# A change to a kernel

A Trainium2 kernel in raw Bass. Each change is traced through the code before it is run; then its result is given, and at the end why.

## The inputs

From the reference program:

~~~python
kernel_name = 'mk_adaln_d2_jaxref_r8_5ba522'
~~~

The reference program's inputs, by name, type and shape:

~~~text
L0_attn_x: float32 [2, 1024, 128]
L0_attn_w_qkv: float32 [384, 128]
L0_attn_b_qkv: float32 [384]
L0_attn_w_lepe: float32 [128, 1, 3]
L0_attn_b_lepe: float32 [128]
L0_ffn_wqkv: float32 [2, 128, 1536]
L0_ffn_q_scale: float32 [2, 64]
L0_ffn_k_scale: float32 [2, 64]
L0_ffn_wo: float32 [2, 512, 128]
L0_ffn_ln_g: float32 [2, 128]
L0_ffn_ln_b: float32 [2, 128]
L0_ffn_w1: float32 [2, 128, 682]
L0_ffn_b1: float32 [2, 682]
L0_ffn_w2: float32 [2, 341, 128]
L0_ffn_b2: float32 [2, 128]
L0_c: float32 [2, 128]
L0_wmod: float32 [128, 768]
L1_attn_Wq: float32 [128, 128]
L1_attn_bq: float32 [128]
L1_attn_Wk: float32 [128, 128]
L1_attn_bk: float32 [128]
L1_attn_Wv: float32 [128, 128]
L1_attn_bv: float32 [128]
L1_attn_gamma: float32 [128]
L1_attn_beta: float32 [128]
L1_ffn_Wg: float32 [4, 128, 4]
L1_ffn_bg: float32 [4, 4]
L1_ffn_W1: float32 [4, 128, 512]
L1_ffn_b1: float32 [4, 512]
L1_ffn_W2: float32 [4, 512, 128]
L1_ffn_b2: float32 [4, 128]
L1_c: float32 [2, 128]
L1_wmod: float32 [128, 768]
~~~

## The kernel

This version passes the check below. Parts that the changes do not touch are left out, as marked.

~~~python
from contextlib import ExitStack, contextmanager
import numpy as np
import concourse.bass as bass
import concourse.mybir as mybir
F32 = mybir.dt.float32
BF16 = mybir.dt.bfloat16
F32R = mybir.dt.float32r
ALU = mybir.AluOpType
ACT = mybir.ActivationFunctionType
AX = mybir.AxisListType
P = 128
BATCH, SEQ, DIM = 2, 1024, 128
TOK = BATCH * SEQ
CHUNK = 512
CHUNKS = TOK // CHUNK
TILES = TOK // P
SEQ_TILES = SEQ // P
EPS = 1e-5
HEADS, HEAD_DIM = 16, 8
GROUP = 4
GROUPS = HEADS // GROUP
# ... lines 22 to 44 left out
def shape_constants():
# ... lines 46 to 73 left out
    scale = (base[None, :] ** power[:, None]).astype(f)
# ... lines 75 to 78 left out
    c["xpos"] = np.stack([(cos * scale).T[i], (sin * scale).T[i] * sign,
                          (cos / scale).T[i], (sin / scale).T[i] * sign], 1).astype(f)
# ... lines 81 to 92 left out
    before = nc.snapshot_sems()
# ... lines 94 to 96 left out
@contextmanager
def rearmed(nc, *names):
    with scope(nc):
        yield sems(nc, *names)
def prologue(nc, k, A):
    PARTS = 6
    c_in, w_in, ident_in, loaded, silu, mods, exps, chain, ones_made, pads_stored = sems(
        nc, "c_loaded", "wmod_loaded", "identity_loaded", "residents_loaded", "silu_ready", "mod_ready", "exp_ready",
        "mod_chain", "ones_made", "pad_rows_stored")
    ctx = ExitStack()
    with ctx:
        w = ctx.enter_context(nc.sbuf_tensor("wmod", [P, 2, PARTS * DIM], F32))
        e = ctx.enter_context(nc.sbuf_tensor("silu_tmp", [P, 4], F32))
        s = ctx.enter_context(nc.sbuf_tensor("silu_c", [P, 4], F32))
        t = ctx.enter_context(nc.sbuf_tensor("gate_tmp", [P, 2, 2, BATCH], F32))
        ones = ctx.enter_context(nc.sbuf_tensor("pad_ones", [P, SEQ], F32))
        ps = k.psum[:, 0, 0:2 * PARTS * BATCH].rearrange("p (l m b) -> p l m b", l=2, b=BATCH)
        block = ctx.enter_context(nc.Block())
        @block.sync
        def _(sp):
            sp.dma_start(k.c[:, :], A["c"]).then_inc(c_in, 16)
            for l in range(2):
                sp.dma_start(w[:, l, :], A[f"wmod{l}"]).then_inc(w_in, 16)
            sp.dma_start(k.ident[:, :], A["identity"]).then_inc(ident_in, 16)
            sp.dma_start(k.ones_mean[:, :], A["ones_mean"]).then_inc(loaded, 16)
            sp.wait_ge(ones_made, 1)
            for which in range(2):
                for b in range(BATCH):
                    sp.dma_start(k.parts[which, b, :, SPLIT_ROWS:HEAD_ROWS, :], ones[:, :]).then_inc(pads_stored, 16)
            sp.wait_ge(loaded, 32)
            sp.wait_ge(pads_stored, 16 * 2 * BATCH)
        @block.gpsimd
        def _(pool):
            pool.memset(ones[:, :], 1.0).then_inc(ones_made, 1)
        @block.scalar
        def _(act):
            act.dma_start(k.x[:, :], A["x"]).then_inc(loaded, 16)
            act.wait_ge(c_in, 16)
            act.activation(e[:, :], k.c[:, :], ACT.Exp, scale=-1.0).then_inc(exps, 1)
        @block.tensor
        def _(pe):
            pe.wait_ge(w_in, 32)
            pe.wait_ge(silu, 1)
            for l in range(2):
                for m in range(PARTS):
                    last = pe.matmul(ps[:, l, m, :], w[:, l, m * DIM:(m + 1) * DIM],
                                     s[:, l * BATCH:(l + 1) * BATCH], start=True, stop=True)
            last.then_inc(mods, 1)
        @block.vector
        def _(dve):
            n = [0]
            def link(ins):
                n[0] += 1
# ... lines 150 to 155 stand in the diff
            dve.tensor_tensor(s[:, :], k.c[:, :], e[:, :], ALU.mult).then_inc(silu, 1)
            dve.wait_ge(mods, 1)
            link(dve.tensor_copy(k.mod[:, :, :, :], ps))
            link(dve.tensor_scalar(k.mod[:, :, 1::3, :], k.mod[:, :, 1::3, :], 1.0, None, ALU.add))
            link(dve.tensor_scalar(t[:, :, :, :], k.mod[:, :, 2::3, :], 0.0, 2.0, ALU.is_ge, ALU.mult))
            link(dve.tensor_scalar(t[:, :, :, :], t[:, :, :, :], -1.0, None, ALU.add))
            link(dve.tensor_tensor(k.mod[:, :, 2::3, :], k.mod[:, :, 2::3, :], t[:, :, :, :], ALU.mult))
            link(dve.tensor_scalar(k.mod[:, :, 2::3, :], k.mod[:, :, 2::3, :], 0.25, None, ALU.max))
            link(dve.tensor_tensor(k.mod[:, :, 2::3, :], k.mod[:, :, 2::3, :], t[:, :, :, :], ALU.mult))
            dve.wait_ge(ident_in, 16)
            dve.tensor_copy(k.ident_bf[:, :], k.ident[:, :])
LN_SEMS = ("mean", "centred", "squared", "var", "rooted", "inverse", "spread", "scaled", "shifted")
def layer_norm(nc, k, tag, src, dst, scale, shift, residual=None, names=sems):
    mean, centred, squared, var, rooted, inverse, spread, scaled, shifted = names(nc, *(f"{tag}_{n}" for n in LN_SEMS))
    ctx = ExitStack()
    with ctx:
        d = ctx.enter_context(nc.sbuf_tensor(f"{tag}_centred_x", [P, TOK], F32))
        sq = ctx.enter_context(nc.sbuf_tensor(f"{tag}_square", [P, TOK], F32))
        dev = ctx.enter_context(nc.sbuf_tensor(f"{tag}_deviation", [P, TILES], F32))
        inv = ctx.enter_context(nc.sbuf_tensor(f"{tag}_inverse", [P, TILES], F32))
        at = [slice(c * CHUNK, (c + 1) * CHUNK) for c in range(CHUNKS)]
        tiles = [slice(4 * c, 4 * c + 4) for c in range(CHUNKS)]
        var_bank = [k.psum[:, 4 + c % 2, 4 * c:4 * c + 4] for c in range(CHUNKS)]
        spread_bank = [k.psum[:, i, :] for i in (6, 7, 0, 1)]
        block = ctx.enter_context(nc.Block())
        @block.tensor
        def _(pe):
            for c in range(CHUNKS):
                pe.matmul(k.psum[:, c, :], k.ones_mean[:, :], src[:, at[c]], start=True, stop=True).then_inc(mean, 1)
            def variance(c):
                pe.wait_ge(squared, c + 1)
                if c >= 2:
                    pe.wait_ge(rooted, c - 1)
                for t in range(4):
                    i = 4 * c + t
                    last = pe.matmul(var_bank[c][:, t:t + 1], sq[:, i * P:(i + 1) * P], k.ones_mean[:, 0:1],
                                     start=True, stop=True)
                last.then_inc(var, 1)
            def spread_inverse(c):
                pe.wait_ge(inverse, c + 1)
                for t in range(4):
                    i = 4 * c + t
                    last = pe.matmul(spread_bank[c][:, t * P:(t + 1) * P], inv[:, i:i + 1].broadcast_to([P, P]),
                                     k.ident[:, :], start=True, stop=True)
                last.then_inc(spread, 1)
            for c in range(CHUNKS + 1):
                if c < CHUNKS:
                    variance(c)
                if c:
                    spread_inverse(c - 1)
        @block.scalar
        def _(act):
# ... lines 208 to 226 left out
        def _(dve):
# ... lines 228 to 233 left out
            def rescale(c):
                dve.wait_ge(spread, c + 1)
                dve.scalar_tensor_tensor(d[:, at[c]], d[:, at[c]], scale(c * CHUNK // SEQ), spread_bank[c],
# ... lines 237 to 253 left out
class OperandRing:
# ... lines 255 to 260 left out
    def load(self, sp, unit):
        r, heads = unit % RING, slice(unit % GROUPS * GROUP, (unit % GROUPS + 1) * GROUP)
        for which, tile in enumerate((self.q[r], self.k[r])):
            sp.dma_start(tile[:, :].bitcast(F32), self.parts[which, unit // GROUPS, heads].rearrange("h x t -> (h x) t"))\
              .then_inc(self.loaded[r], 16)
def project_heads(nc, k, tag, h, A, rotary, operands):
# ... lines 267 to 273 left out
    with ctx:
        def sb(name, shape, dt=F32):
            return ctx.enter_context(nc.sbuf_tensor(f"{tag}_{name}", shape, dt))
# ... lines 277 to 356 left out
        def _(act):
# ... lines 358 to 360 left out
            def exp_low(s):
                act.wait_ge(floored, s + 1)
                act.activation(tmp[:, s, :], tmp[:, s, :], ACT.Exp).then_inc(exped, 1)
# ... lines 364 to 402 left out
            def times_sin(s):
                dve.wait_ge(swapped, s + 1)
                dve.wait_ge(cosined, s + 1)
                dve.tensor_tensor(val[:, s, :], bank[2 + s % 2], sin[:, pos(s)], ALU.mult).then_inc(swap_drained, 1)
            def lo(s):
                dve.wait_ge(hi_done, s + 1)
                low_part(dve, of(part[1], s), val[:, s, :], of(part[0], s)).then_inc(lo_done, 1)
            for s in range(NU + 4):
                if rotary and s < NU:
                    ramps(s)
                if rotary and 1 <= s < NU + 1:
                    times_cos(s - 1)
                if rotary and 2 <= s < NU + 2:
                    times_sin(s - 2)
                if s >= 4:
                    lo(s - 4)
                if not rotary and s % 2 == 1 and s < NU:
                    c = s // 2
                    dve.wait_ge(v_done, c + 1)
                    dve.tensor_tensor(same[:, cols[c]], vraw[:, cols[c]], vraw[:, cols[c]], ALU.is_equal)\
                       .then_inc(sined, 1)
                    dve.memset(k.v_ch[:, cols[c]], 0.0).then_inc(sined, 1)
                    dve.wait_ge(sined, 2 * c + 2)
                    dve.copy_predicated(k.v_ch[:, cols[c]], same[:, cols[c]].bitcast(mybir.dt.uint32),
                                        vraw[:, cols[c]]).then_inc(v_clean, 1)
        @block.gpsimd
        def _(pool):
            def feature_sum(s):
                pool.wait_ge(exped, s + 1)
                pool.wait_ge(drained, s + 1)
                pool.tensor_tensor(val[:, s, :], val[:, s, :], tmp[:, s, :], ALU.add).then_inc(feature, 1)
            def rotary_sum(s):
                pool.wait_ge(swap_drained, s + 1)
                pool.tensor_tensor(val[:, s, :], val[:, s, :], tmp[:, s, :], ALU.add).then_inc(operand, 1)
            if rotary:
                for s in range(NU + 2):
                    if s < NU:
                        feature_sum(s)
                    if s >= 2:
                        rotary_sum(s - 2)
def attention(nc, k, tag, scale, causal, operands, pool_aside=None):
    (hm_ready, ring_ready, ring_free, st_ready, exp_done, pv_done,
     v_staged, v_ready0, masked, evacuated, hi_done, rec_done, tri_loaded) = sems(
        nc, *(f"{tag}_{n}" for n in (
            "max_parts_ready", "ring_filled",
            "ring_drained", "scores_ready", "exp_done", "values_added", "v_staged", "v_cleared",
            "diagonal_masked", "sums_evacuated", "max_hi_done", "reciprocal_ready",
            "triangle_loaded")))
    (z_stored,) = sems(nc, f"{tag}_z_stored")
    m_rows = sems(nc, *(f"{tag}_max_rows_loaded{half}" for half in range(2)))
    STEPS = 2 * SEQ_TILES
    MAXES = GROUP * SEQ_TILES
# ... lines 455 to 461 stand in the diff
            return ctx.enter_context(nc.sbuf_tensor(f"{tag}_{name}", shape, dt))
        q_op, k_op, loaded = operands.q, operands.k, operands.loaded
        probs = sb("probs", [P, PB, GROUP, CHUNK])
        stage_v = [sb(f"v1_{r}", [P, SEQ_TILES, GROUP, 32]) for r in range(RING)]
        neg = sb("neg_max", [P, SEQ_TILES, GROUP])
        neg_parts = sb("neg_parts", [P, SEQ_TILES, GROUP, 2], BF16)
        neg_rows = sb("neg_rows", [2 * GROUP, SEQ], F32R)
        sums = sb("sums", [P, 2, CHUNK])
        rec = sb("rec", [P, 4, GROUP])
        if causal:
            stage_vo = [sb(f"v0_{r}", [P, SEQ_TILES, GROUP, 32]) for r in range(RING)]
            only_ones = sb("only_ones", [P, 32])
            diag = sb("diag", [P, 2, GROUP, P])
            triangle = sb("triangle", [P, P])
        st_bank = [k.psum[:, i, :] for i in range(3)]
        ring = [k.psum[:, 3 + 2 * i:5 + 2 * i, :].rearrange("p a n -> p (a n)") for i in range(2)]
        out_bank = k.psum[:, 7, :]
        def loop(engine, body):
            for it in range(UNITS):
                body(it, it - 1 if it else None, it // RING, it % RING)
        def is_last(it):
            return isinstance(it, int) and it == UNITS - 1
        def entries(it):
            first, last = isinstance(it, int) and it == 0, is_last(it)
            out = []
            for s in range(STEPS):
                for arg in (2 * s + AHEAD, 2 * s + 1 + AHEAD):
                    if arg < MAXES:
                        out.append((s, "max", arg, 0))
                    elif not last:
                        out.append((s, "max", arg - MAXES, 1))
                if s == 1 and not first:
                    out.append((s, "turn", 1, -1))
                if s == 5:
                    out.append((s, "rows", 1, 0))
                if s == SEQ_TILES + 1:
                    out.append((s, "turn", 0, 0))
                if s == SEQ_TILES + 5 and not last:
                    out.append((s, "rows", 0, 1))
            return out
        def base_of(it):
            return FIRST if isinstance(it, int) and it == 0 else it * ENTRIES + (FIRST - 1)
        def parity(it):
            return FIRST % 2 if isinstance(it, int) and it == 0 else (FIRST + ENTRIES - 1) % 2
        def max_at(arg):
            half, rest = arg // (MAXES // 2), arg % (MAXES // 2)
            return (2, 0, 3, 1)[rest % 4], 4 * half + rest // 4
        def done(it, kind, arg):
            return base_of(it) + [e[1:3] for e in entries(it)].index((kind, arg)) + 1
        block = ctx.enter_context(nc.Block())
        @block.sync
        def _(sp):
            def rows(it, half):
                sp.wait_ge(ring_free, FIRST if it + half == 0 else done(it, "rows", 1) if half else done(it - 1, "rows", 0))
                for j in range(GROUP):
                    sp.dma_start(q_op[it % RING][HEAD_ROWS * j + SPLIT_ROWS:HEAD_ROWS * j + ROWS,
                                                 half * CHUNK:(half + 1) * CHUNK].bitcast(F32),
                                 neg_rows[2 * j:2 * j + 2, half * CHUNK:(half + 1) * CHUNK].bitcast(F32)).then_inc(m_rows[half], 16)
            def store_z(it):
                b, g = it // GROUPS, it % GROUPS
                sp.wait_ge(ring_free, done(it, "turn", 0) + 1 if is_last(it) else done(it + 1, "turn", 1))
                for j in range(GROUP):
                    sp.dma_start(k.z[b, g * GROUP + j].rearrange("(t p) d -> p t d", p=P),
                                 k.att[:, :, it, j * HEAD_DIM:(j + 1) * HEAD_DIM]).then_inc(z_stored, 16)
            for unit in range(1, RING):
                operands.load(sp, unit)
            rows(0, 0)
            for it in range(UNITS):
                rows(it, 1)
                if it + 1 < UNITS:
                    rows(it + 1, 0)
                if it + RING < UNITS:
                    sp.wait_ge(exp_done, GROUP * STEPS * (it + 1))
                    operands.load(sp, it + RING)
                if causal:
                    store_z(it)
            if causal:
                sp.wait_ge(z_stored, 16 * GROUP * UNITS)
        @block.tensor
        def _(pe):
            def claim(n, base, odd):
                if not (isinstance(base, int) and base + n < 2):
                    pe.wait_ge(ring_free, base + n - 1)
                return ring[(n + odd) % 2]
            def max_half(buf, arg, r, half):
                j, t = max_at(arg)
                rows = slice(HEAD_ROWS * j, HEAD_ROWS * j + SPLIT_ROWS)
                return pe.matmul(buf[:, half * CHUNK:(half + 1) * CHUNK], q_op[r][rows, t * P:(t + 1) * P],
                                 k_op[r][rows, half * CHUNK:(half + 1) * CHUNK], start=True, stop=True)
            def entry(n, base, odd, kind, arg, it):
                buf = claim(n, base, odd)
                if kind == "rows":
                    pe.wait_ge(hm_ready, 2 * it + arg + 1)
                    for t in range(4):
                        last = pe.matmul(buf[0:2 * GROUP, t * P:(t + 1) * P],
                                         neg_parts[:, arg * 4 + t, :, :].rearrange("p h c -> p (h c)"),
                                         k.ident_bf[:, :], start=True, stop=True)
                else:
                    pe.wait_ge(evacuated, 2 * it + arg + 1)
                    for t in range(4):
                        last = pe.transpose(buf[:, t * P:(t + 1) * P], sums[:, arg, t * P:(t + 1) * P], k.ident[:, :])
                last.then_inc(ring_ready, 1)
            def score(it, r, s, j):
                half, t = s // SEQ_TILES, s % SEQ_TILES
                e = GROUP * s + j
                if not (isinstance(it, int) and GROUP * STEPS * it + e < 3):
                    pe.wait_ge(exp_done, it * (GROUP * STEPS) + e - 2)
                rows = slice(HEAD_ROWS * j, HEAD_ROWS * j + ROWS)
# ... lines 570 to 575 stand in the diff
                if s == 0:
                    pe.wait_ge(v_staged, it + 1)
                if t == 0 and not (isinstance(it, int) and 2 * it + half == 0):
                    pe.wait_ge(evacuated, 2 * it + half)
                first, final = t == 0, t == SEQ_TILES - 1
# ... lines 581 to 587 stand in the diff
                    if full < CHUNK:
                        last = pe.matmul(out[:, full:CHUNK], only_ones[:, :], pr[:, full:CHUNK],
                                         start=first, stop=final, skip_group_check=causal)
                if causal and 0 <= t - 4 * half < 4:
                    pe.wait_ge(masked, it * SEQ_TILES + t + 1)
                    at = (t - 4 * half) * P
                    for j in range(GROUP):
# ... lines 595 to 600 stand in the diff
                for s in range(STEPS):
                    if s % SEQ_TILES == 0:
                        pe.wait_ge(m_rows[s // SEQ_TILES], 16 * GROUP * (it + 1))
                    for j in range(0, GROUP, 2):
                        n, (at, kind, arg, later) = todo[0] if todo else (0, (s + 1, "", 0, 0))
                        paired = at == s and kind == "max"
                        score(it, r, s, j)
                        if paired:
                            todo.pop(0)
                            if later and arg == 0:
                                pe.wait_ge(loaded[(r + 1) % RING], 32 * (uses + (r + 1) // RING + 1))
                            buf = claim(n, base, odd)
                            max_half(buf, arg, (r + later) % RING, 0)
                        score(it, r, s, j + 1)
                        if paired:
                            max_half(buf, arg, (r + later) % RING, 1).then_inc(ring_ready, 1)
                    if s >= 1:
                        values(it, r, s - 1)
                    elif before is not None:
                        values(before, (r - 1) % RING, STEPS - 1)
                    while todo and todo[0][1][0] == s:
                        n, (_, kind, arg, later) = todo.pop(0)
                        entry(n, base, odd, kind, arg, before if later < 0 else it + later)
                if is_last(it):
                    values(it, r, STEPS - 1)
                    entry(len(entries(it)), base, odd, "turn", 1, it)
            def first():
                pe.wait_ge(loaded[0], 32)
# ... lines 629 to 634 stand in the diff
                    n += 1
                    if arg == MAXES // 2 + 1:
                        entry(n, 0, 0, "rows", 0, 0)
                        n += 1
            first()
            loop(pe, body)
        @block.scalar
        def _(act):
            def take_sums(it, half):
                act.wait_ge(pv_done, it * STEPS + (half + 1) * SEQ_TILES)
                act.activation(sums[:, half, :], out_bank, ACT.Copy).then_inc(evacuated, 1)
            def body(it, before, uses, r):
                for s in range(STEPS):
                    for j in range(GROUP):
                        e = GROUP * s + j
# ... lines 650 to 656 stand in the diff
                        if j == 0 and s == SEQ_TILES + 1:
                            take_sums(it, 0)
                if is_last(it):
                    take_sums(it, 1)
            loop(act, body)
        @block.vector
        def _(dve):
            def entry(n, base, odd, kind, arg, it):
                buf = ring[(n + odd) % 2]
                dve.wait_ge(ring_ready, base + n + 1)
                if kind == "max":
                    j, t = max_at(arg)
                    ins = dve.tensor_reduce(neg[:, t, j:j + 1], buf, AX.X, ALU.max, negate=True)
                    ins.then_inc(ring_free, 1)
                    if (arg + 1) % (MAXES // 2) == 0:
                        half = arg // (MAXES // 2)
                        at = slice(4 * half, 4 * half + 4)
                        dve.wait_ge(ring_free, base + n + 1)
                        dve.tensor_copy(neg_parts[:, at, :, 0], neg[:, at, :]).then_inc(hi_done, 1)
                        dve.wait_ge(hi_done, 2 * it + half + 1)
                        dve.tensor_tensor(neg_parts[:, at, :, 1], neg[:, at, :], neg_parts[:, at, :, 0], ALU.subtract)\
                           .then_inc(hm_ready, 1)
                elif kind == "rows":
                    if not (isinstance(it, int) and it == 0):
                        dve.wait_ge(m_rows[arg], 16 * GROUP * it)
                    dve.wait_ge(hm_ready, 2 * it + arg + 1)
                    dve.tensor_copy(neg_rows[:, arg * CHUNK:(arg + 1) * CHUNK], buf[0:2 * GROUP, 0:CHUNK])\
                       .then_inc(ring_free, 1)
                else:
                    tile = buf[:, 0:CHUNK].rearrange("p (t h c) -> p t h c", t=4, c=32)
                    if is_last(it):
                        dve.wait_ge(ring_free, base + n)
                    dve.reciprocal(rec[:, :, :], tile[:, :, :, HEAD_DIM]).then_inc(rec_done, 1)
                    dve.wait_ge(rec_done, 2 * it + arg + 1)
                    out = k.att[:, 4 * arg:4 * arg + 4, it, :].rearrange("p t (h c) -> p t h c", c=HEAD_DIM)
                    num = tile[:, :, :, 0:HEAD_DIM]
                    by = rec[:, :, :].unsqueeze(3).broadcast_to([P, 4, GROUP, HEAD_DIM])
                    dve.tensor_tensor(out, num, by, ALU.mult).then_inc(ring_free, 1)
            def body(it, before, uses, r):
                odd = parity(it)
                for n, (s, kind, arg, later) in enumerate(entries(it)):
                    entry(n, base_of(it), odd, kind, arg, before if later < 0 else it + later)
                if is_last(it):
                    entry(len(entries(it)), base_of(it), odd, "turn", 1, it)
            def first():
                n = 0
                for arg in range(AHEAD):
                    entry(n, 0, 0, "max", arg, 0)
                    n += 1
                    if arg == MAXES // 2 + 1:
                        entry(n, 0, 0, "rows", 0, 0)
                        n += 1
            first()
            loop(dve, body)
        @block.gpsimd
        def _(pool):
            if causal:
                pool.dma_start(triangle[:, :], k.A["triangle"]).then_inc(tri_loaded, 16)
                pool.wait_ge(tri_loaded, 16)
            stages = stage_v + (stage_vo if causal else [])
            for t in stages:
                pool.memset(t[:, :, :, :], 0.0).then_inc(v_ready0, 1)
            n = len(stages)
            if causal:
                pool.memset(only_ones[:, :], 0.0).then_inc(v_ready0, 1)
                n += 1
            pool.wait_ge(v_ready0, n)
            for t in stage_v:
                pool.memset(t[:, :, :, HEAD_DIM:HEAD_DIM + 1], 1.0).then_inc(v_ready0, 1)
            n += RING
            if causal:
                pool.memset(only_ones[:, HEAD_DIM:HEAD_DIM + 1], 1.0).then_inc(v_ready0, 1)
                n += 1
            pool.wait_ge(v_ready0, n)
            def stage(it, r):
                src = k.v_tok[:, :, it, :].rearrange("p t (h c) -> p t h c", c=HEAD_DIM)
                if causal:
                    pool.tensor_copy(stage_vo[r][:, :, :, 0:HEAD_DIM], src)
                pool.tensor_copy(stage_v[r][:, :, :, 0:HEAD_DIM], src).then_inc(v_staged, 1)
            def body(it, before, uses, r):
                if not is_last(it):
                    if not (isinstance(it, int) and it == 0):
                        pool.wait_ge(pv_done, it * STEPS)
                    stage(it + 1, (r + 1) % RING)
                if causal:
                    for t in range(SEQ_TILES):
                        s = t if t < 4 else SEQ_TILES + t
                        pool.wait_ge(exp_done, it * (GROUP * STEPS) + GROUP * (s + 1))
                        if not (isinstance(it, int) and it * SEQ_TILES + t < 2):
                            back = t - 2 if t >= 2 else t + 6
# ... lines 747 to 753 stand in the diff
            if pool_aside is not None:
                pool_aside(pool)
            loop(pool, body)
class Lepe:
    def __init__(self, nc, k, A, ctx):
        self.loaded, self.taps_done = sems(nc, "taps_loaded", "taps_done")
        self.tap = ctx.enter_context(nc.sbuf_tensor("lepe_taps", [P, 4], F32))
        self.acc = ctx.enter_context(nc.sbuf_tensor("lepe", [P, BATCH, SEQ], F32))
        self.term = ctx.enter_context(nc.sbuf_tensor("lepe_term", [P, BATCH, SEQ], F32))
        self.v = k.v_ch[:, :].rearrange("p (b n) -> p b n", b=BATCH)
        self.source = A["lepe"]
    def convolve(self, pool):
        tap, acc, term, v = self.tap, self.acc, self.term, self.v
        pool.dma_start(tap[:, :], self.source).then_inc(self.loaded, 16)
        pool.wait_ge(self.loaded, 16)
        pool.tensor_scalar(acc[:, :, :], v, tap[:, 1:2], tap[:, 3:4], ALU.mult, ALU.add).then_inc(self.taps_done, 1)
        n = 1
        for weight, dst, src in ((0, slice(1, SEQ), slice(0, SEQ - 1)), (2, slice(0, SEQ - 1), slice(1, SEQ))):
            pool.wait_ge(self.taps_done, n)
            pool.tensor_scalar(term[:, :, dst], v[:, :, src], tap[:, weight:weight + 1], None, ALU.mult)\
                .then_inc(self.taps_done, 1)
            pool.wait_ge(self.taps_done, n + 1)
            pool.tensor_tensor(acc[:, :, dst], acc[:, :, dst], term[:, :, dst], ALU.add).then_inc(self.taps_done, 1)
            n += 2
def residual_attention(nc, k, tag, lepe):
    turned, drained = sems(nc, f"{tag}_att_turned", f"{tag}_turned_drained")
    gate = lambda b: k.mod[:, 0, 2, b:b + 1]
    acc, x = lepe.acc, k.x[:, :].rearrange("p (b n) -> p b n", b=BATCH)
    with nc.Block() as block:
        @block.tensor
        def _(pe):
            for c in range(CHUNKS):
                b, t0 = c // 2, c % 2 * 4
                for t in range(4):
                    last = pe.transpose(k.psum[:, c, t * P:(t + 1) * P],
                                        k.att[:, t0 + t, b * GROUPS:(b + 1) * GROUPS, :].rearrange("p g c -> p (g c)"),
                                        k.ident[:, :])
                last.then_inc(turned, 1)
        @block.vector
        def _(dve):
            def add_gated(c):
                b, at = c // 2, slice(c % 2 * CHUNK, (c % 2 + 1) * CHUNK)
                dve.wait_ge(drained, c + 1)
                dve.scalar_tensor_tensor(x[:, b, at], acc[:, b, at], gate(b), x[:, b, at], ALU.mult, ALU.add)
            for c in range(CHUNKS):
                b, at = c // 2, slice(c % 2 * CHUNK, (c % 2 + 1) * CHUNK)
                dve.wait_ge(turned, c + 1)
                dve.tensor_tensor(acc[:, b, at], acc[:, b, at], k.psum[:, c, :], ALU.add).then_inc(drained, 1)
                if c:
                    add_gated(c - 1)
            add_gated(CHUNKS - 1)
def windowed_layers(nc, k, A, part):
    with ExitStack() as ctx:
        def sb(name, shape, dt=F32):
            return ctx.enter_context(nc.sbuf_tensor(f"win_{name}", shape, dt))
# ... lines 809 to 897 left out
def head_pair(nc, k, s, A, l, j):
    NB = 4
    NS = 3
    TURN, VALUES = 3, 5
    with (rearmed(nc, "pair_projected", "pair_squared", "pair_sums", "pair_rooted", "pair_floored", "pair_inverse",
# ... lines 903 to 909 left out
          nc.sbuf_tensor("pair_sq", [P, 2, 2, CHUNK], F32) as sq,
          nc.sbuf_tensor("pair_tmp", [P, 2, 4, CHUNK], F32) as tmp,
          nc.sbuf_tensor("pair_first_root", [P, 1], F32) as first_root,
          nc.sbuf_tensor("win_sm", [P, NB, 2, KEYS], F32) as sm,
          nc.sbuf_tensor("win_p", [P, NB, 2, 2 * P], F32) as pr,
          nc.sbuf_tensor("win_pt", [P, NB, 2, 2, P], F32) as pt,
          nc.sbuf_tensor("win_max", [P, TILES, 2], F32) as mx,
          nc.sbuf_tensor("win_nb", [P, TILES, 2], F32) as nb,
          nc.sbuf_tensor("win_rs", [P, TILES, 2], F32) as rs,
          nc.sbuf_tensor("win_ri", [P, TILES, 2], F32) as ri,
# ... lines 920 to 939 left out
        def _(pe):
# ... lines 941 to 992 left out
            def turn(i):
# ... lines 994 to 996 left out
                for e in range(2):
                    for a in near(i):
                        last = pe.transpose(t_bank(i)[:, e, a, :], pr[:, i % NB, e, a * P:(a + 1) * P], k_ident)
# ... lines 1000 to 1026 left out
        def _(act):
# ... lines 1028 to 1054 left out
            for i in range(TILES + TURN):
                if i < TILES:
# ... lines 1057 to 1061 left out
                    for e in range(2):
                        act.activation(pr[:, i % NB, e, WINDOW:2 * P], sm[:, i % NB, e, :], ACT.Exp,
                                       bias=nb[:, i, e:e + 1], scale=s.q_scale[:, 0, i, e:e + 1],
# ... lines 1065 to 1136 left out
        def _(pool):
# ... lines 1138 to 1144 left out
            pool.memset(pr[:, :, :, 0:WINDOW], 0.0).then_inc(cleared, 1)
            for i in range(TILES):
# ... lines 1147 to 1149 left out
                pool.tensor_tensor(pr[:, i % NB, :, WINDOW:2 * P], pr[:, i % NB, :, WINDOW:2 * P],
# ... lines 1151 to 1173 left out
def geglu(nc, k, s):
    NT = len(HID_TILES)
    with (rearmed(nc, "ffn_h_high", "ffn_h_split", "ffn_a", "ffn_g", "ffn_gelu", "ffn_gated", "ffn_out", "ffn_added") as
          (high, split, a_ready, g_ready, gelu_done, gated, out_ready, added),
          nc.sbuf_tensor("ffn_gelu_x", [P, 2, NT, CHUNK], F32) as gelu,
          nc.sbuf_tensor("ffn_hidden", [P, 2, NT, CHUNK], F32) as hid,
# ... lines 1180 to 1244 left out
def add_heads(nc, k, tag, h, once):
# ... lines 1246 to 1248 left out
    with (nc.sbuf_tensor(f"{tag}_z_raw", [P, TILES, DIM], F32) as raw,
          nc.sbuf_tensor(f"{tag}_z_same", [P, TILES, DIM], F32) as same,
          nc.sbuf_tensor(f"{tag}_z_tok", [P, TILES, DIM], F32) as z, nc.Block() as block):
# ... lines 1252 to 1297 left out
def experts(nc, k, A, part):
    with ExitStack() as ctx:
        def sb(name, shape, dt=F32):
            return ctx.enter_context(nc.sbuf_tensor(f"moe_{name}", shape, dt))
# ... lines 1302 to 1369 left out
        with (nc.Fori(0, ROUNDS) as r,
# ... lines 1371 to 1378 left out
            def _(pe):
# ... lines 1380 to 1400 left out
                def turn_weights(c):
# ... lines 1402 to 1404 left out
                    for t in range(4):
                        last = pe.matmul(k.psum[0:W_ROWS, 6, t * P:(t + 1) * P],
                                         w_parts[:, 4 * c + t, :, :].rearrange("p a e -> p (a e)"),
                                         k.ident_bf[:, :], start=True, stop=True)
# ... lines 1409 to 1436 left out
            def _(act):
# ... lines 1438 to 1447 left out
                for n in range(NSTEP):
# ... lines 1449 to 1456 left out
                    if n == 0:
                        act.wait_ge(shifted, 1)
                        act.activation(ex[:, :, :], ex[:, :, :], ACT.Exp).then_inc(exped, 1)
# ... lines 1460 to 1485 left out
            def _(dve):
                n = [0]
                def link(ins):
                    n[0] += 1
                    ins.then_inc(chain, 1)
# ... lines 1491 to 1511 left out
                   .then_inc(shifted, 1)
                for e in range(EXPERTS):
                    dve.memset(rank[:, :, e:e + 1], float(EXPERTS - 1 - e)).then_inc(chain, 1)
                    n[0] += 1
                for d in range(1, EXPERTS):
                    m = EXPERTS - d
                    link(dve.tensor_tensor(wins[:, :, 0:m], logit[:, :, 0:m], logit[:, :, d:EXPERTS], ALU.is_ge))
                    link(dve.tensor_tensor(rank[:, :, d:EXPERTS], rank[:, :, d:EXPERTS], wins[:, :, 0:m], ALU.add))
                    link(dve.tensor_tensor(rank[:, :, 0:m], rank[:, :, 0:m], wins[:, :, 0:m], ALU.subtract))
                link(dve.tensor_scalar(rank[:, :, :], rank[:, :, :], 2.0, None, ALU.is_lt))
                dve.wait_ge(exped, 1)
                link(dve.tensor_tensor(ex[:, :, :], ex[:, :, :], rank[:, :, :], ALU.mult))
                link(dve.tensor_reduce(total[:, :], ex[:, :, :], AX.X, ALU.add))
                link(dve.reciprocal(total[:, :], total[:, :]))
                link(dve.tensor_tensor(weight[:, :, :], ex[:, :, :], wide(total[:, :].unsqueeze(2)), ALU.mult))
                for a in range(W_PARTS):
                    dve.tensor_copy(w_parts[:, :, a, :], weight[:, :, :]).then_inc(parts, 1)
                    if a + 1 < W_PARTS:
                        dve.wait_ge(parts, a + 1)
                        link(dve.tensor_tensor(weight[:, :, :], weight[:, :, :], w_parts[:, :, a, :], ALU.subtract))
                def weigh(i):
                    dve.wait_ge(down_done, i + 1)
                    dve.wait_ge(copied, i + 1)
                    if i >= 2:
                        dve.wait_ge(added, i - 1)
                    dve.scalar_tensor_tensor(term[:, i % 2, :], k.psum[:, 4 + i % 2, :],
                                             b2[:, i % EXPERTS:i % EXPERTS + 1], spread_w[:, i % 2, :],
                                             ALU.add, ALU.mult).then_inc(weighted, 1)
                def split_cur(c):
                    dve.wait_ge(added, EXPERTS * (c + 1))
                    high_part(dve, cur_high[:, cols[c]], cur[:, cols[c]]).then_inc(cur_high_done, 1)
                    dve.wait_ge(cur_high_done, c + 1)
                    low_part(dve, cur_low[:, cols[c]], cur[:, cols[c]], cur_high[:, cols[c]]).then_inc(cur_split, 1)
                for i in range(NSTEP):
                    if i + 1 < NSTEP:
                        split_hidden(i + 1)
                    weigh(i)
                    if i % EXPERTS == 2 and i > EXPERTS:
                        split_cur(i // EXPERTS - 1)
                split_cur(CHUNKS - 1)
        with nc.Block() as block:
            @block.vector
            def _(dve):
                for c in range(CHUNKS):
                    dve.scalar_tensor_tensor(k.x[:, cols[c]], cur[:, cols[c]], part(1, 5)(c * CHUNK // SEQ),
                                             k.x[:, cols[c]], ALU.mult, ALU.add)
def build(nc, A, out, stages="ABCD"):
    k = Core()
    k.A = A
    with ExitStack() as ctx:
        def sb(name, shape, dt=F32):
            return ctx.enter_context(nc.sbuf_tensor(name, shape, dt))
# ... lines 1564 to 1569 stand in the diff
        k.mod = sb("mod", [P, 2, 6, BATCH])
        k.psum = ctx.enter_context(nc.psum_tensor("psum", [P, 8, 512], F32))
        k.parts = nc.dram_tensor("qk_parts", (2, BATCH, HEADS, HEAD_ROWS, SEQ), F32).ap()
        k.z = nc.dram_tensor("z_heads", (BATCH, HEADS, SEQ, HEAD_DIM), F32).ap()
        prologue(nc, k, A)
        m = k.mod
        def part(l, i):
            return lambda b: m[:, l, i, b:b + 1]
        if "A" in stages:
            with scope(nc), ExitStack() as a:
                k.v_ch = a.enter_context(nc.sbuf_tensor("v_ch0", [P, TOK], F32))
                k.v_tok = a.enter_context(nc.sbuf_tensor("v_tok0", [P, SEQ_TILES, UNITS, 32], F32))
                k.att = a.enter_context(nc.sbuf_tensor("att0", [P, SEQ_TILES, UNITS, 32], F32))
                lepe = Lepe(nc, k, A, a)
                with ExitStack() as ring:
                    operands = OperandRing(nc, k, "att0", ring)
                    with nc.sbuf_tensor("h0", [P, TOK], F32) as h:
                        layer_norm(nc, k, "ln0", k.x, h, part(0, 1), part(0, 0))
                        project_heads(nc, k, "rot", h, A, True, operands)
                    attention(nc, k, "att0", 1.0 / float(np.sqrt(HEAD_DIM)), False, operands, lepe.convolve)
                residual_attention(nc, k, "res0", lepe)
        if "B" in stages:
            with scope(nc):
                windowed_layers(nc, k, A, part)
        if "C" in stages:
            with scope(nc):
                causal_block(nc, k, A, part)
        if "D" in stages:
            with scope(nc):
                experts(nc, k, A, part)
        (stored,) = sems(nc, "x_stored")
        with nc.Block() as block:
            @block.sync
            def _(sp):
                sp.dma_start(out, k.x[:, :]).then_inc(stored, 16)
                sp.wait_ge(stored, 16)
def lay_out(inputs):
    i = {n: np.asarray(a) for n, a in inputs.items()}
    f = np.ascontiguousarray
    A = dict(shape_constants())
    A["x"] = f(i["L0_attn_x"].reshape(TOK, DIM).T)
    A["c"] = f(np.concatenate([i["L0_c"], i["L1_c"]]).T)
    A["wmod0"], A["wmod1"] = i["L0_wmod"], i["L1_wmod"]
    A["rot_w"] = f(i["L0_attn_w_qkv"].T)
    A["rot_b"] = f(i["L0_attn_b_qkv"].reshape(3, DIM).T)
    A["lepe"] = f(np.concatenate([i["L0_attn_w_lepe"][:, 0, :], i["L0_attn_b_lepe"][:, None]], 1))
    A["plain_w"] = f(np.concatenate([i[f"L1_attn_W{n}"].T for n in "qkv"], 1))
    A["plain_b"] = f(np.concatenate([i[f"L1_attn_b{n}"] for n in "qkv"]).reshape(3, DIM).T)
    A["norm_cols"] = f(np.stack([i["L1_attn_gamma"], i["L1_attn_beta"]], 1))
    A["moe_w1"] = f(i["L1_ffn_W1"].transpose(1, 0, 2))
    A["moe_w2"] = f(i["L1_ffn_W2"].reshape(EXPERTS, FF_TILES, P, DIM).transpose(2, 0, 1, 3))
    A["moe_b1"] = f(i["L1_ffn_b1"].reshape(EXPERTS, FF_TILES, P).transpose(2, 0, 1))
# ... lines 1622 to 1655 left out
~~~

## The check

Each version is built for the chip and then run in the instruction-level simulator with its race detector on. The run must end, and the outputs must be finite and agree with the reference within bounds. A version can fail by a data race, a semaphore race, a deadlock, NaN or inf, wrong values, a read of memory that it has not written, or a refusal by the build. The simulator fills memory that was never written with NaN and refuses most reads of bytes that still belong to an earlier tile.

## Change 1, to the kernel above

~~~diff
--- before.py
+++ after.py
@@ -150,6 +150,8 @@
                 ins.then_inc(chain, 1)
                 dve.wait_ge(chain, n[0])
             dve.memset(k.eps[:, :], EPS)
+            dve.memset(k.busy_bf[:, :], 0.375)
+            dve.memset(k.zero_bf[:, :], 0.0)
             dve.wait_ge(exps, 1)
             link(dve.tensor_scalar(e[:, :], e[:, :], 1.0, None, ALU.add))
             link(dve.reciprocal(e[:, :], e[:, :]))
@@ -455,7 +457,7 @@
     ENTRIES = MAXES + 2 + 2
     AHEAD = 22
     FIRST = AHEAD + 1
-    PB = 4
+    PB = 5
     ctx = ExitStack()
     with ctx:
         def sb(name, shape, dt=F32):
@@ -570,6 +572,10 @@
                 mm = pe.matmul(st_bank[(r + e) % 3], k_op[r][rows, t * P:(t + 1) * P],
                                q_op[r][rows, half * CHUNK:(half + 1) * CHUNK], start=True, stop=True)
                 mm.then_inc(st_ready, 1)
+            def stir():
+                for j in range(GROUP):
+                    pe.matmul(out_bank[32 * j:32 * j + 32, :], k.zero_bf[:, :], k.busy_bf[:, :],
+                              start=False, stop=False, skip_group_check=True)
             def values(it, r, s):
                 half, t = s // SEQ_TILES, s % SEQ_TILES
                 pe.wait_ge(exp_done, it * (GROUP * STEPS) + GROUP * (s + 1))
@@ -581,7 +587,7 @@
                 full = CHUNK if not causal else min(max(t - 4 * half, 0) * P, CHUNK)
                 for j in range(GROUP):
                     out = out_bank[32 * j:32 * j + 32, :]
-                    pr = probs[:, s % PB, j, :]
+                    pr = probs[:, (it * STEPS + s) % PB, j, :]
                     if full:
                         last = pe.matmul(out[:, 0:full], stage_v[r][:, t, j, :], pr[:, 0:full],
                                          start=first, stop=final and full == CHUNK, skip_group_check=causal)
@@ -595,6 +601,8 @@
                         last = pe.matmul(out_bank[32 * j:32 * j + 32, at:at + P], stage_vo[r][:, t, j, :],
                                          diag[:, t % 2, j, :], start=False, stop=final, skip_group_check=True)
                 last.then_inc(pv_done, 1)
+                if not final:
+                    stir()
             def body(it, before, uses, r):
                 base, odd = base_of(it), parity(it)
                 todo = list(enumerate(entries(it)))
@@ -629,6 +637,9 @@
                 n = 0
                 for arg in range(AHEAD):
                     buf = claim(n, 0, 0)
+                    if arg >= AHEAD // 2:
+                        for _ in range(3):
+                            pe.matmul(buf[:, 0:CHUNK], k.ident_bf[:, :], k.busy_bf[:, :], start=True, stop=True)
                     for half in range(2):
                         last = max_half(buf, arg, 0, half)
                     last.then_inc(ring_ready, 1)
@@ -650,7 +661,7 @@
                         act.wait_ge(st_ready, it * (GROUP * STEPS) + e + 1)
                         if j == 0 and not (isinstance(it, int) and it * STEPS + s < PB):
                             act.wait_ge(pv_done, it * STEPS + s - PB + 1)
-                        ins = act.activation(probs[:, s % PB, j, :], st_bank[(r + e) % 3], ACT.Exp, scale=scale)
+                        ins = act.activation(probs[:, (it * STEPS + s) % PB, j, :], st_bank[(r + e) % 3], ACT.Exp, scale=scale)
                         ins.then_inc(exp_done, 1)
                         if j == 0 and s == 1 and before is not None:
                             take_sums(before, 1)
@@ -747,7 +758,7 @@
                             sb_ = back if back < 4 else SEQ_TILES + back
                             pool.wait_ge(pv_done, (it if t >= 2 else it - 1) * STEPS + sb_ + 1)
                         at = (t % 4) * P
-                        pool.tensor_tensor(diag[:, t % 2, :, :], probs[:, s % PB, :, at:at + P],
+                        pool.tensor_tensor(diag[:, t % 2, :, :], probs[:, (it * STEPS + s) % PB, :, at:at + P],
                                            triangle[:, :].unsqueeze(1).broadcast_to([P, GROUP, P]), ALU.mult)\
                             .then_inc(masked, 1)
             stage(0, 0)
@@ -1564,6 +1575,8 @@
         k.x = sb("x_ch", [P, TOK])
         k.ident = sb("ident", [P, P])
         k.ident_bf = sb("ident_bf", [P, P], BF16)
+        k.busy_bf = sb("busy_bf", [P, CHUNK], BF16)
+        k.zero_bf = sb("zero_bf", [P, 32], BF16)
         k.ones_mean = sb("ones_mean_sb", [P, P])
         k.c = sb("c_cols", [P, 2 * BATCH])
         k.eps = sb("eps", [P, 1])
~~~

### Trace

1. The diff, in order:
- Prologue DVE: two memsets, `k.busy_bf` to 0.375 and `k.zero_bf` to 0, with no increment.
- Attention: `PB = 4` becomes 5, so `probs` is [128, 5, 4, 512] F32.
- PE: new `stir()`, four bf16 matmuls of `zero_bf` and `busy_bf` into `out_bank` (bank 7).
- `values`: the `probs` slot becomes `(it * STEPS + s) % PB`, and `stir()` follows when `not final`.
- `first`: three bf16 matmuls into `buf[:, 0:CHUNK]` for arg 11 to 21.
- ACT and Pool: the same slot formula.
- `build`: `busy_bf` [128, 512] BF16 and `zero_bf` [128, 32] BF16.

2. Who writes the new constants before they are read? `dve.memset(k.busy_bf[:, :], 0.375)` and `dve.memset(k.zero_bf[:, :], 0.0)` cover both tiles whole, under the names used later. They stand after `k.eps`, with no operand in common with their neighbours. 0.375 is exact in bf16. The PE reads come in a later `nc.Block()`. The order therefore rests on the boundary of the prologue block, whose code is not printed. Within the prologue the same DVE queue later waits for `mods` and runs a chain of awaited instructions; the Trainium skill gives the VectorE queue as strict FIFO, so both memsets are executed ahead of those. The final `k.ident_bf` copy, also without an increment and later than both, crosses the same boundary to PE.

3. Do writer and readers agree on slots? STEPS is 16. All four sites must use the new formula, since 16 % 5 is 1.
- it = 0, s = 0..4: ACT writes slots 0..4. The guard `it * STEPS + s < PB` exempts exactly g = 0..4.
- it = 0, s = 5: ACT writes slot 0 after `pv_done >= 1`, the increment that ends step 0, the last user of slot 0.
- it = 1, s = 0: g = 16, slot 1. The wait is 16 - 5 + 1 = 12, which ends g = 11, slot 1. This matches.
- it = 7, s = 15: g = 127, slot 2; the wait is 123, ending g = 122, slot 2.
The deferred call `values(before, ..., STEPS - 1)` passes `before` as `it`, so at it = 1 it reads g = 15, slot 0, which ACT wrote at it = 0, s = 15. At that moment ACT may be at g = 16 or further, but slot 0 is next written at g = 20, after `pv_done >= 16`, the increment of that very call.
`loop` runs a Python `range`, so `it` is an integer and the index is a constant.

4. Does Pool read the right slot, and is it protected from ACT? Pool uses s = 0..3 and 12..15, the steps for which PE takes the branch `0 <= t - 4 * half < 4`. For it = 1, t = 4: s = 12, g = 28, slot 3, after `exp_done >= 64 + 52 = 116`, which is all four heads of g = 28. ACT rewrites slot 3 at g = 33 after `pv_done >= 29`. PE makes the 29th increment only after `pe.wait_ge(masked, 8 + 5)`, Pool's 13th product, this one. Pool's read is ordered before the overwrite. The formulas are the same at all four sites.

5. Could five slots block anything? PE's `score` waits on `exp_done`, and ACT's waits on `pv_done` become lower by one at each step. No wait is raised, and the `masked` and `diag` waits are untouched. No cycle arises here.

6. Does `stir` damage the accumulated sums? With a stationary [128, 32] and moving [128, 512], each output is [32, 512], one quadrant of one bank at partitions 0, 32, 64, 96. Both operands are bf16 and the output is fp32 PSUM. The product is 0 × 0.375 = 0 in every term. With `start=False` the Trainium skill's PSUM page says that a matmul adds where the bit is set and overwrites where it is clear. The question is whether any column has a clear bit over live data.
- Non-causal, t = 0: full = 512, `start=True` writes all 512 columns of every quadrant, so every bit is set.
- Causal, half 0, t = 0: full = 0, so `only_ones` writes columns 0:512 with start. Half 1, t = 0: `max(0 - 4, 0)` gives 0, likewise.
In both, each quadrant has one starting matmul that covers it, before the first `stir`. Later value matmuls do not start. So zero is added to defined values and no partial sum is overwritten.

7. Can `stir` collide with ACT's `take_sums`? ACT reads bank 7 after `pv_done >= it * 16 + 8` or `+ 16`, the increments of t = 7, where `final` is true and no `stir` follows. The last one in a half follows t = 6 and stands before the t = 7 matmuls; matmuls complete in program order by the skill, so the awaited increment comes after it. The next write is t = 0 of the following half, behind `pe.wait_ge(evacuated, 2 * it + half)`. For it = 0, half 1 the wait is 1, the evacuation of half 0. Its `stir` comes after that wait. No bank access is left unordered.

8. Does `stir` upset the open group? It has `stop=False` and `skip_group_check=True`, so it neither opens nor closes one. The final value matmul still carries the stop. Column tiles of one bank may be written together, and all these matmuls use 128 rows, so no distinct row tiles meet.

9. The added matmuls in `first`: `ident_bf` [128, 128] by `busy_bf` [128, 512] gives [128, 512], one bank, the first of the two-bank `buf`. They follow `claim(n, 0, 0)`. For arg = 11 with no rows entry so far, n = 11 and the wait is `ring_free >= 10`, which frees use 9 of the same buffer. For arg 18 to 21, n is one larger because of the rows entry after arg 17, and both sides count that. Then `max_half(..., 0)` with `start=True` overwrites all 128 partitions and 512 columns of that bank. DVE reads only after `ring_ready`, incremented by the last `max_half`. The filler values 0.375 never reach DVE. A 128-row matmul takes every row group, including that of the following head, and completes before it in program order.

10. Space: `probs` grows by 4 × 512 × 4 = 8192 bytes per partition inside attention, and the constants add 1024 + 64 bytes everywhere. For att0 the printed tiles with RING of 3 come to about: x 8 KiB, v_ch, v_tok, att, acc and term 40 KiB, operands 24 KiB, probs 40 KiB, stages 12 KiB, rows and sums 8 KiB, small ones under 3 KiB, near 135 KiB against about 208. RING itself is not printed, nor are the full totals of the causal, windowed and expert stages.

11. Forecast: nothing traced breaks. The riskiest new access is `stir` writing bank 7 between value steps; it is closed by `if not final:`, by the covering start at t = 0, and by the `evacuated` wait. The remaining doubt is the unprinted space totals of other stages, where 1088 bytes are added. The version is expected to pass.

Verdict before the run: it passes the check (chance of passing: 83 in 100).

### Result

The version passed the check. It also gave the right result on a Trainium2 chip.

## Why change 1 passed

A near version failed with a data race:

~~~text
RaceCondition: Single-core race (core 0)
READ(att0_probs) without proper synchronization with prior op WRITE(att0_probs) which is Activation instruction #108, but this READ is only synchronized with Activation instructions through #107.
Prior Instruction I-3934 : ACT Activation wait:S[att0_scores_ready]>=66 out=[dt.float32@att0_probs_set+512:[[10240, 128], [1, 512]]] in=[dt.float32@psum_set+1024:[[4096, 128], [1, 512]], 0, 0.35355339059327373, 0] func=ActivationFunctionType.Exp  update:S[att0_exp_done]++1
[cut]
~~~

From that version to this one:

~~~diff
--- before.py
+++ after.py
@@ -588,5 +588,5 @@
                 for j in range(GROUP):
                     out = out_bank[32 * j:32 * j + 32, :]
-                    pr = probs[:, s % PB, j, :]
+                    pr = probs[:, (it * STEPS + s) % PB, j, :]
                     if full:
                         last = pe.matmul(out[:, 0:full], stage_v[r][:, t, j, :], pr[:, 0:full],
@@ -662,5 +662,5 @@
                         if j == 0 and not (isinstance(it, int) and it * STEPS + s < PB):
                             act.wait_ge(pv_done, it * STEPS + s - PB + 1)
-                        ins = act.activation(probs[:, s % PB, j, :], st_bank[(r + e) % 3], ACT.Exp, scale=scale)
+                        ins = act.activation(probs[:, (it * STEPS + s) % PB, j, :], st_bank[(r + e) % 3], ACT.Exp, scale=scale)
                         ins.then_inc(exp_done, 1)
                         if j == 0 and s == 1 and before is not None:
@@ -759,5 +759,5 @@
                             pool.wait_ge(pv_done, (it if t >= 2 else it - 1) * STEPS + sb_ + 1)
                         at = (t % 4) * P
-                        pool.tensor_tensor(diag[:, t % 2, :, :], probs[:, s % PB, :, at:at + P],
+                        pool.tensor_tensor(diag[:, t % 2, :, :], probs[:, (it * STEPS + s) % PB, :, at:at + P],
                                            triangle[:, :].unsqueeze(1).broadcast_to([P, GROUP, P]), ALU.mult)\
                             .then_inc(masked, 1)
~~~

The likeliest break is the slot index once `PB` is 5. ACT waits for `pv_done >= it * STEPS + s - PB + 1`, so it frees the slot of global step g - 5. That is right only if the slot is taken from g, as in `probs[:, (it * STEPS + s) % PB, j, :]`. With `PB = 4` the old `s % PB` was equal to it, because 16 % 4 is 0; 16 % 5 is 1.

In the near version unit 0, step 15 and unit 1, step 0 both take slot 0. ACT at unit 1, step 0 waits only for `pv_done >= 12`, while step 15 is unread. The message fits: the write waits for scores_ready >= 66, which is 64 + 1 + 1, so unit 1, step 0, j = 1, and its offset 512 is slot 0, j = 1. The reader is likely PE in `values(before, ..., STEPS - 1)`: `score` for j = 3 has waited for `exp_done >= 65`, one increment short of that write, which matches "through #107" against #108. The rule comes from the code; the message confirms it.

With the new index, step 16 takes slot 1, and slot 0 returns at step 20 behind `pv_done >= 16`. The Pool site carries the same index for the causal call; the message is about att0, which is not causal.

The trace in hindsight. The forecast was right, and step 3 decided it: it set 16 % 5 = 1 against the `pv_done` wait and followed the deferred `values` call to step 20. False in step 3, "All four sites", and in step 4, "the same at all four sites": three sites index `probs`, namely PE in `values`, ACT and Pool. Step 11 is also short where it says that 1088 bytes are added in the other stages: the causal call of `attention` gains the 8192 bytes of `probs` as well. The slot and wait values, the Pool case (116, 29, 13), the `claim` count and the 135 KiB sum recount as stated. Step 2 rested on the unprinted block boundary, and step 10 on a guessed `RING` of 3 and unprinted totals of other stages. The pass settles the space doubt and, in the simulator, the ordering of the new constants; the chip run gave a right result too.

To carry over. When a change alters the depth of a buffer ring whose reuse wait counts steps across the outer trips, check that the step count per outer trip is still a multiple of the depth; if not, with that wait every writer and reader must index by the global step that the reuse wait counts, the deferred call included.
